# Pacing of the last two blocks' token scatters on the Pool queue

A Trainium2 kernel in raw Bass, reviewed for correctness before it was run.

## The reference

~~~python
import numpy as np
import jax
import jax.numpy as jnp
def _softmax(x, axis=-1):
    return jax.nn.softmax(x, axis=axis)
def _gelu(x):
    return jax.nn.gelu(x, approximate=True)
def _silu(x):
    return jax.nn.silu(x)
def _sigmoid(x):
    return jax.nn.sigmoid(x)
def _layernorm(x, axis=-1, eps=1e-05):
    m = jnp.mean(x, axis=axis, keepdims=True)
    v = jnp.var(x, axis=axis, keepdims=True)
    return (x - m) / jnp.sqrt(v + eps)
def _scatter_add(tgt, idx, src, axis=0):
    return tgt.at[idx].add(src)
def _segment_sum(src, seg, n):
    return jax.ops.segment_sum(src, seg, n)
kernel_name = 'mk_sandwich_d1_jaxref_r8_27681c'
def setup_inputs(seed: int=0):
    np.random.seed(seed)
    _w = jnp.asarray
    def _L0_attn_setup():
        import jax, jax.numpy as jnp
        import numpy as np
        BLOCK = 32
        NUM_HEADS = 16
        HEAD_DIM = 128
        FP4_GRID = jnp.array([0.0, 0.5, 1.0, 1.5, 2.0, 3.0, 4.0, 6.0], dtype=jnp.float32)
        def quantize_to_mxfp4(w, block_size=BLOCK):
            D, F = w.shape
            blocks = w.reshape(D // block_size, block_size, F)
            amax = jnp.max(jnp.abs(blocks), axis=1)
            e = jnp.floor(jnp.log2(jnp.maximum(amax, 1e-12) / 6.0))
            scale = jnp.exp2(e)
            v = blocks / scale[:, None, :]
            idx = jnp.argmin(jnp.abs(jnp.abs(v)[..., None] - FP4_GRID), axis=-1)
            codes = jnp.sign(v) * FP4_GRID[idx]
            return (codes.reshape(D, F).astype(jnp.float32), scale.astype(jnp.float32))
        def _mxfp4_matmul(x, codes, scales, block_size=BLOCK):
            w = codes * jnp.repeat(scales, block_size, axis=0)
            return x @ w
        key = jax.random.key(seed)
        ks = jax.random.split(key, 9)
        B, S, D = (2, 256, 256)
        feat = NUM_HEADS * HEAD_DIM
        x = jax.random.normal(ks[0], (B, S, D), dtype=jnp.float32)
        def make_w(k, din, dout):
            w = jax.random.normal(k, (din, dout), dtype=jnp.float32) * (1.0 / np.sqrt(din))
            return quantize_to_mxfp4(w, BLOCK)
        wq_codes, wq_scales = make_w(ks[1], D, feat)
        wk_codes, wk_scales = make_w(ks[2], D, feat)
        wv_codes, wv_scales = make_w(ks[3], D, feat)
        wo_codes, wo_scales = make_w(ks[4], feat, D)
        bq = jnp.zeros((feat,), jnp.float32)
        bk = jnp.zeros((feat,), jnp.float32)
        bv = jnp.zeros((feat,), jnp.float32)
        bo = jnp.zeros((D,), jnp.float32)
        return {'x': x, 'wq_codes': wq_codes, 'wq_scales': wq_scales, 'bq': bq, 'wk_codes': wk_codes, 'wk_scales': wk_scales, 'bk': bk, 'wv_codes': wv_codes, 'wv_scales': wv_scales, 'bv': bv, 'wo_codes': wo_codes, 'wo_scales': wo_scales, 'bo': bo}
    _L0_attn_in = _L0_attn_setup()
    def _L0_ffn_setup():
        import jax, jax.numpy as jnp
        import numpy as np
        TOP_K = 6
        N_GROUP = 8
        TOPK_GROUP = 3
        CAPACITY = 96
        RSF = 1.0
        key = jax.random.key(seed)
        ks = jax.random.split(key, 8)
        B, S, H = (1, 512, 256)
        E, M = (64, 176)
        MS = 352
        sc = 0.02
        return {'hidden_states': jax.random.normal(ks[0], (B, S, H), jnp.float32), 'gate_weight': jax.random.normal(ks[1], (E, H), jnp.float32) * sc, 'Wg': jax.random.normal(ks[2], (E, M, H), jnp.float32) * sc, 'Wu': jax.random.normal(ks[3], (E, M, H), jnp.float32) * sc, 'Wd': jax.random.normal(ks[4], (E, H, M), jnp.float32) * sc, 'Sg': jax.random.normal(ks[5], (MS, H), jnp.float32) * sc, 'Su': jax.random.normal(ks[6], (MS, H), jnp.float32) * sc, 'Sd': jax.random.normal(ks[7], (H, MS), jnp.float32) * sc}
    _L0_ffn_in = _L0_ffn_setup()
    _d = {'L0_attn_x': _L0_attn_in['x'], 'L0_attn_wq_codes': _L0_attn_in['wq_codes'], 'L0_attn_wq_scales': _L0_attn_in['wq_scales'], 'L0_attn_bq': _L0_attn_in['bq'], 'L0_attn_wk_codes': _L0_attn_in['wk_codes'], 'L0_attn_wk_scales': _L0_attn_in['wk_scales'], 'L0_attn_bk': _L0_attn_in['bk'], 'L0_attn_wv_codes': _L0_attn_in['wv_codes'], 'L0_attn_wv_scales': _L0_attn_in['wv_scales'], 'L0_attn_bv': _L0_attn_in['bv'], 'L0_attn_wo_codes': _L0_attn_in['wo_codes'], 'L0_attn_wo_scales': _L0_attn_in['wo_scales'], 'L0_attn_bo': _L0_attn_in['bo'], 'L0_ffn_gate_weight': _L0_ffn_in['gate_weight'], 'L0_ffn_Wg': _L0_ffn_in['Wg'], 'L0_ffn_Wu': _L0_ffn_in['Wu'], 'L0_ffn_Wd': _L0_ffn_in['Wd'], 'L0_ffn_Sg': _L0_ffn_in['Sg'], 'L0_ffn_Su': _L0_ffn_in['Su'], 'L0_ffn_Sd': _L0_ffn_in['Sd']}
    _x0 = _d['L0_attn_x']
    _d['L0_attn_x'] = jax.random.normal(jax.random.fold_in(jax.random.key(seed), 1), (16, 256, 256), dtype=_x0.dtype)
    del _x0
    return _d
def reference(L0_attn_x, L0_attn_wq_codes, L0_attn_wq_scales, L0_attn_bq, L0_attn_wk_codes, L0_attn_wk_scales, L0_attn_bk, L0_attn_wv_codes, L0_attn_wv_scales, L0_attn_bv, L0_attn_wo_codes, L0_attn_wo_scales, L0_attn_bo, L0_ffn_gate_weight, L0_ffn_Wg, L0_ffn_Wu, L0_ffn_Wd, L0_ffn_Sg, L0_ffn_Su, L0_ffn_Sd):
    def _L0_attn_ref(x, wq_codes, wq_scales, bq, wk_codes, wk_scales, bk, wv_codes, wv_scales, bv, wo_codes, wo_scales, bo):
        import jax, jax.numpy as jnp
        import numpy as np
        BLOCK = 32
        NUM_HEADS = 16
        HEAD_DIM = 128
        FP4_GRID = jnp.array([0.0, 0.5, 1.0, 1.5, 2.0, 3.0, 4.0, 6.0], dtype=jnp.float32)
        def quantize_to_mxfp4(w, block_size=BLOCK):
            D, F = w.shape
            blocks = w.reshape(D // block_size, block_size, F)
            amax = jnp.max(jnp.abs(blocks), axis=1)
            e = jnp.floor(jnp.log2(jnp.maximum(amax, 1e-12) / 6.0))
            scale = jnp.exp2(e)
            v = blocks / scale[:, None, :]
            idx = jnp.argmin(jnp.abs(jnp.abs(v)[..., None] - FP4_GRID), axis=-1)
            codes = jnp.sign(v) * FP4_GRID[idx]
            return (codes.reshape(D, F).astype(jnp.float32), scale.astype(jnp.float32))
        def _mxfp4_matmul(x, codes, scales, block_size=BLOCK):
            w = codes * jnp.repeat(scales, block_size, axis=0)
            return x @ w
        B, S, D = x.shape
        q = _mxfp4_matmul(x, wq_codes, wq_scales) + bq
        k = _mxfp4_matmul(x, wk_codes, wk_scales) + bk
        v = _mxfp4_matmul(x, wv_codes, wv_scales) + bv
        q = q.reshape(B, S, NUM_HEADS, HEAD_DIM)
        k = k.reshape(B, S, NUM_HEADS, HEAD_DIM)
        v = v.reshape(B, S, NUM_HEADS, HEAD_DIM)
        scores = jnp.einsum('bqhd,bkhd->bhqk', q, k) / jnp.sqrt(jnp.float32(HEAD_DIM))
        attn = jax.nn.softmax(scores, axis=-1)
        out = jnp.einsum('bhqk,bkhd->bqhd', attn, v).reshape(B, S, NUM_HEADS * HEAD_DIM)
        return _mxfp4_matmul(out, wo_codes, wo_scales) + bo
    def _L0_ffn_ref(hidden_states, gate_weight, Wg, Wu, Wd, Sg, Su, Sd):
        import jax, jax.numpy as jnp
        import numpy as np
        TOP_K = 6
        N_GROUP = 8
        TOPK_GROUP = 3
        CAPACITY = 96
        RSF = 1.0
        B, S, H = hidden_states.shape
        E, M, _ = Wg.shape
        K, NG, TG, C = (TOP_K, N_GROUP, TOPK_GROUP, CAPACITY)
        x = hidden_states.reshape(-1, H)
        T = x.shape[0]
        logits = x.astype(jnp.float32) @ gate_weight.astype(jnp.float32).T
        scores = jax.nn.softmax(logits, axis=-1)
        group_scores = scores.reshape(T, NG, E // NG).max(axis=-1)
        _, gidx = jax.lax.top_k(group_scores, TG)
        gmask = jnp.zeros((T, NG), scores.dtype).at[jnp.arange(T)[:, None], gidx].set(1.0)
        smask = jnp.repeat(gmask, E // NG, axis=1)
        tmp_scores = jnp.where(smask > 0, scores, 0.0)
        topk_w, topk_i = jax.lax.top_k(tmp_scores, K)
        topk_w = topk_w * RSF
        flat = topk_i.reshape(-1)
        oh = jax.nn.one_hot(flat, E, dtype=jnp.int32)
        pos = jnp.sum(jnp.cumsum(oh, axis=0) * oh, axis=-1) - 1
        slot = flat * C + jnp.minimum(pos, C - 1)
        tok = jnp.arange(T * K) // K
        buf = jnp.zeros((E * C, H), x.dtype).at[slot].set(x[tok]).reshape(E, C, H)
        g = jnp.einsum('ech,emh->ecm', buf, Wg)
        u = jnp.einsum('ech,emh->ecm', buf, Wu)
        out = jnp.einsum('ecm,ehm->ech', jax.nn.silu(g) * u, Wd).reshape(E * C, H)
        yk = out[slot].reshape(T, K, H)
        y = jnp.sum(yk * topk_w[..., None].astype(yk.dtype), axis=1)
        shared = jax.nn.silu(x @ Sg.T) * (x @ Su.T) @ Sd.T
        return (y + shared).reshape(B, S, H)
    x = L0_attn_x
    x = x + _layernorm(_L0_attn_ref(_layernorm(x, axis=-1), L0_attn_wq_codes, L0_attn_wq_scales, L0_attn_bq, L0_attn_wk_codes, L0_attn_wk_scales, L0_attn_bk, L0_attn_wv_codes, L0_attn_wv_scales, L0_attn_bv, L0_attn_wo_codes, L0_attn_wo_scales, L0_attn_bo), axis=-1)
    x = x + _layernorm(_L0_ffn_ref(_layernorm(x, axis=-1), L0_ffn_gate_weight, L0_ffn_Wg, L0_ffn_Wu, L0_ffn_Wd, L0_ffn_Sg, L0_ffn_Su, L0_ffn_Sd), axis=-1)
    return x
_drawn_inputs = setup_inputs
def setup_inputs(seed=0):
    import zlib
    import numpy as np
    out = dict(_drawn_inputs(seed))
    spreads = {'L0_attn_bq': (0.0, 0.1),
     'L0_attn_bk': (0.0, 0.1),
     'L0_attn_bv': (0.0, 0.1),
     'L0_attn_bo': (0.0, 0.1)}
    factors = {}
    for name, (base, spread) in spreads.items():
        noise = np.random.default_rng([zlib.crc32(name.encode()), seed]).standard_normal(out[name].shape)
        drawn = base * np.exp(spread * noise) if base else spread * noise
        out[name] = jnp.asarray(drawn.astype(out[name].dtype))
    for name, factor in factors.items():
        out[name] = (out[name] * factor).astype(out[name].dtype)
    return out
~~~

## The kernel before

This version passed the check below.

Parts that the change does not touch are left out, as marked.

~~~python
from contextlib import ExitStack
import concourse.bass as bass
from concourse import mybir
F32 = mybir.dt.float32
F16 = mybir.dt.float16
U32 = mybir.dt.uint32
I32 = mybir.dt.int32
ALU = mybir.AluOpType
ACT = mybir.ActivationFunctionType
AX = mybir.AxisListType.X
NP = 8
NH = 16
NI = NP * NH
NU = 2 * NI
D = 256
E = 64
CAP = 96
NST = 8
W_AT = (0, 0, 1, 2, 2, 3, 4, 5, 5, 6, 7, 7, 8, 9, 11, 12, 13, 13, 13, 14, 15, 16, 16, 17)
W_LEAD = (1, 1, 2)
CHECK_AT = (0, 1, 1, 2, 2, 2, 3, 3, 4, 5, 5, 5, 8, 8, 8, 9, 9, 10, 12, 12, 12, 14, 15, 15, 15, 16, 16, 17, 18, 19, 19,
 19)
FLAG_AT = 19
BRANCH_AT = 24
SCALE = 128.0 ** -0.5
SX, SW, SV, SP_, SO = 4.0, 4.0, 2.0, 64.0, 128.0
SG, SA = 64.0, 64.0
GROUPS = (6, 7, 0, 1, 2, 3, 4, 5)
BATCH = ((0, 1), (2, 3), (4, 5, 6), (7, 8, 9), (10, 11, 12), (13, 14, 15))
MIXED = (9, 11, 13, 15)
PLAIN = [i for i in range(16) if i not in MIXED]
AHEAD = 2
REPEATS = 8
DIRECT = (8, 10, 12, 14)
POOL_LAST = ("s0 s1 s2 s3 s4 s5 s6 s7 x0 x1 s9 x2 s11 x3 s13 x4 s15 x5 x6 x7 "
             "x8 x10 x12 x14").split()
SUMMED = [int(n[1:]) for n in POOL_LAST if n[0] == "s"]
S95, SO95 = 1024.0, 64.0
SL = S95 * SO95
DVE_LAST = "b0 b1 b2 b3 b4 v9 b5 v11 v13 v15".split()
EPS = 1e-5
RSQRT_MAGIC = float(0x5F3759DF)
FAR = 1.0e6
ROW = D + E + 1
NRING = 18
LATE = 6
INTO = {2: ("U", 18), 8: ("U", 19), 14: ("U", 20), 20: ("D", 6), 26: ("U", 21), 32: ("U", 22), 38: ("U",
        23), 44: ("D", 7)}
INTO.update({46 + 2 * g: ("W", g) for g in range(8)})
NB = 6
NBZ, BUF_ZERO_AT = CAP * E // 256, 20
NA = 112
NYZ, Y_ZERO_AT = 2 * (2 * NP - LATE), 68
NPT = 3
ORDER = {'pe': ([('S', 0), ('S', -1), ('Q', -2), ('V', -6), ('K', -2), ('PV', 4), ('WO', 6), ('bg', 0)],
# ... lines 56 to 62 left out
PAIRS = ("Q", "K", "V")
def lags(who, name):
    return [lag for part in ORDER[who] for n, lag in part if n == name]
FIRST = {n: max([1] + [(1 - lag) // 2 for who in ORDER for lag in lags(who, n)]) for n in PAIRS}
FIRST["V"] = max(FIRST["V"], 3)
FIRST.update({"O": 0})
WO_LAG = max(lags("pe", "WO"))
TAIL_AT = 2 * ((max(WO_LAG, max(lags("act", "O")), max(lags("dve", "O"))) - 3 + 1) // 2)
# ... lines 71 to 89 left out
TURN_X = (12, 16)
X_SHIFT = 4
TURN_P = (21, 23)
SHARED_AT = (214, 215, 216, 217)
PE_AT = (24, 32)
STORE_AT = (22, 25)
PROLOGUE = {"act": "wxwwxwxww", "dve": "xxxxxxxxxxxxxxxxxwxwxwwww"}
KEEP_AT = (30, 39)
PLACE = {'x': {'dve': ((1, 2), (2, 3), (2, 4), (3, 2), (5, 1), (5, 2), (5, 4), (6, 2), (6, 5), (6, 6), (7, 2), (8, 3),
# ... lines 99 to 119 left out
TAIL_ORDER = {'pe': 'U3 U4 D0 U5 U6 U7 c39 U8 c44 U9 D1 U10 c64 U11 D2 U12 U13 U14 c73 U15 D3 U16 U17 D4 D5',
# ... lines 121 to 124 left out
       'h10 s12 y4 h11 h12 s13 s14 s15 h13 y5 h14 h15 s16 y6 y7 s17 h16 h17 y8 y9 y10 y11'}
def tail_work(who, chain, work):
    for name in TAIL_ORDER[who].split():
        if name[0] == "c":
            chain(int(name[1:]))
        else:
            work[name[0]](int(name[1:]))
STEPS = ("U", "D", "s", "h", "a", "l", "hi_w", "lo_w")
DRAIN = {
    ("pe", 256): [("U", 0), ("PV", 4), ("bg", 0)],
    ("pe", 257): [("PV", 4), ("WO", 7), ("WO", 6), ("U", 1), ("bg", 0)],
    ("pe", 258): [("PV", 4), ("bg", 0)],
    ("pe", 259): [("PV", 4), ("WO", 7), ("WO", 6), ("U", 2), ("bg", 0)],
    ("act", 253): ORDER["act"][1] + [("hi_w", 0), ("hi_w", 1)],
    ("act", 255): [("bg", 0), ("P", 1), ("bg", 0), ("O", 5), ("P", 0), ("s", 0), ("hi_w", 2), ("bg", 0)],
    ("act", 257): [("bg", 0), ("bg", 0), ("O", 5), ("hi_w", 3), ("h", 0), ("s", 1), ("bg", 0), ("bg", 0), ("bg", 0)],
    ("dve", 254): [("max", 0), ("O", 6), ("max", -1), ("lo_w", 0), ("lo_w", 1), ("recip", 0), ("bg", 0), ("scale", 0),
                   ("bg", 0)],
    ("dve", 256): [("bg", 0), ("O", 6), ("bg", 0), ("a", 0), ("bg", 0), ("lo_w", 2), ("bg", 0)],
    ("dve", 258): [("bg", 0), ("O", 6), ("bg", 0), ("lo_w", 3), ("bg", 0), ("bg", 0), ("a", 1), ("bg", 0)],
}
REST = {(6, 11): 2, (6, 18): 5, (7, 3): 11, (7, 6): 12, (7, 9): 13, (7, 12): 14, (7, 15): 15, (7, 18): 16, (7, 21): 17}
LB_AT = 14
class Chain:
    def __init__(self, sem, plan):
        self.sem, self.plan, self.n = sem, plan, 0
        self.tail, self.tails = None, 0
    def step(self, engine, slot, fn, waits=(), alone=False):
        before = self.n
        self.n += 1
        if self.tail is not None and slot in (self.tail, self.tail + 101):
            slot = self.tail + self.tails
            self.tails += 1
        def run(eng):
            if not alone:
                eng.wait_ge(self.sem, before)
            for s, v in waits:
                eng.wait_ge(s, v)
            fn(eng).then_inc(self.sem, 1)
        self.plan[engine].setdefault(slot, []).append(run)
        return self.n
    def place(self, engine, fn):
        self.plan[engine].setdefault(self.tail + self.tails, []).append(fn)
        self.tails += 1
def build(nc, x, wc, wsc, wo_c, wo_s, bqkv, bo, gateT, sguT, sdT, ewT, ewd, out):
    ctx = ExitStack()
    with ctx:
        def sb(name, shape, dt=F32):
            return ctx.enter_context(nc.sbuf_tensor(name, shape, dt))
        def sem(name):
            return ctx.enter_context(nc.semaphore(name))
        bank = [ctx.enter_context(nc.psum_tensor(f"bank{i}", [128, 512], F32)) for i in range(8)]
        bS, bV, bO, bACC, bP0, bP1 = bank[0:2], bank[2], bank[3], bank[4:6], bank[6], bank[7]
        Hd = nc.dram_tensor("Hd", [4096, D], F32, kind="Internal").ap()
        Xd = nc.dram_tensor("Xd", [2048, D], F32, kind="Internal").ap()
        BUF = nc.dram_tensor("BUF", [CAP * E, ROW], F32, kind="Internal").ap()
        Y = [nc.dram_tensor(f"Y{i}", [4096, D], F32, kind="Internal").ap() for i in range(2)]
        X = sb("X", [128, 4, 4, D])
        W = sb("W", [128, 4, 2, 4096], F16)
        SCf = sb("SCf", [128, 1408])
        SSf = sb("SSf", [128, 1024])
        XN = sb("XN", [128, 4, D])
        RB = sb("RB", [128, 8192])
        RBh = RB[:, :].bitcast(F16)
        XT = RBh[:, 0:4096].rearrange("p (b l c n) -> p b l c n", b=2, l=2, c=2)
        QK = RB[:, 2048:4096].rearrange("p (b m n) -> p b m n", b=2, m=2)
        V = RBh[:, 8192:16384].rearrange("p (b l t n) -> p b l t n", b=2, l=2, t=4)
        P = sb("P", [128, 2, 512])
        PH = sb("PH", [128, 2, 2, 512], F16)
        PT = sb("PT", [128, 2, 2, 2, 2, 128], F16)
        O = sb("O", [128, 2, 512], F16)
        A = sb("A", [128, 4, D])
        RT = sb("RT", [128, 2, 4, ROW])
        HT = sb("HT", [128, NP, 2, 2, 512], F16)
        SSh = SSf[:, :].bitcast(F16)
        PHB = [PH[:, 0, :, :], PH[:, 1, :, :], SSh[:, 0:1024].rearrange("p (l n) -> p l n", l=2)]
        PTB = [PT[:, 0, :, :, :, :], PT[:, 1, :, :, :, :],
               SSh[:, 1024:2048].rearrange("p (l t c q) -> p l t c q", l=2, t=2, c=2)]
        XH = SCf[:, 0:1024].bitcast(F16).rearrange("p (l c t n) -> p l c t n", l=2, c=2, t=4)
        AH = A[:, :, :].rearrange("p t n -> p (t n)").bitcast(F16).rearrange("p (l c t n) -> p l c t n", l=2, c=2, t=4)
        HTf = HT[:, :, :, :, :].rearrange("p g a b c -> p (g a b c)").bitcast(F32)
        stage = HTf.rearrange("p (k b n) -> p k b n", k=2, b=NST)
        SC_, SS_ = stage[:, 0, :, :], stage[:, 1, :, :]
        W95 = sb("W95", [128, 32, E])
        ident = sb("ident", [128, 128])
        tri = sb("tri", [128, 128], F16)
        ones = sb("ones", [128, 128], F16)
        bo1 = sb("bo1", [128, D])
        unused = sb("unused", [128, 512], F16)
        bqk = sb("bqk", [128, 3, NH])
        gTf = sb("gTf", [128, 2, E])
        gT = sb("gT", [128, 2, 2, E], F16)
        iota64 = sb("iota64", [128, E])
        iota8 = sb("iota8", [128, 8])
        K64 = sb("K64", [128, E])
        tid = sb("tid", [128, 32])
        nm0 = sb("nm0", [128, 4, 2])
        rs = sb("rs", [128, 4, 2])
        rr = sb("rr", [128, 4, 2])
        r64 = sb("r64", [128, 4, 2])
        st = sb("st", [128, 2, 4, 6])
        mv = sb("mv", [128, 2, 4, 2])
        nw = sb("nw", [128, 2, 4, 4])
        Af = A[:, :, :].rearrange("p t n -> p (t n)")
        ST = [st[:, k, :, :] for k in range(2)]
        MV = [mv[:, k, :, :] for k in range(2)]
        NW = [nw[:, k, :, :] for k in range(2)]
        fST = [Af[:, g * 24:(g + 1) * 24].rearrange("p (t n) -> p t n", t=4) for g in range(NP)]
        fMV = Af[:, 192:256].rearrange("p (t n) -> p t n", t=32)
        fNW = Af[:, 256:384].rearrange("p (k t) -> p k t", k=4)
        gm0 = sb("gm0", [128, 4])
# ... lines 236 to 239 left out
        Tm = sb("Tm", [128, 4, E + 2])
        gs = sb("gs", [128, 4, 8])
        g8 = sb("g8", [128, 4, 8])
        gi = sb("gi", [128, 4, 8], U32)
        geq = sb("geq", [128, 4, 3, 8])
        gk = sb("gk", [128, 4, 8])
        t8 = sb("t8", [128, 4, 8])
        Tr = sb("Tr", [128, 4, E + 2])
        M = sb("M", [128, 4, E], F16)
        MC = sb("MC", [128, E], F16)
        Ms = sb("Ms", [128, E])
        L = sb("L", [128, E])
        Ls = sb("Ls", [128, E])
        C1 = sb("C1", [128, 4, E])
        Lt = C1
        lowsum = C1[:, 0, 0:32]
        low1, low2 = Ms[:, 32:33], Ms[0:1, 33:34]
        low3 = Ms[0:1, 34:35].bitcast(U32)
        c8 = sb("c8", [128, 4, 8])
        ix = sb("ix", [128, 2, 4, 8], U32)
        zrow = sb("zrow", [128, ROW])
        Wf = W[:, :, :, :].rearrange("p a b c -> p (a b c)").bitcast(F32)
        at = [0]
        def take(n, dt=F32):
            a = Wf[:, at[0]:at[0] + n]
            at[0] += n
            return a if dt == F32 else a.bitcast(dt)
        sgf = SCf[:, 0:1408].rearrange("p (m c n) -> p m c n", m=2, c=2)
        sdf = XN[:, 0:3, :]
        sgh = take(1408, F16).rearrange("p (l m c n) -> p l m c n", l=2, m=2, c=2)
        sdh = take(768, F16).rearrange("p (l j n) -> p l j n", l=2, j=3)
        sl = take(1024).rearrange("p (b n) -> p b n", b=2)
        af = take(1024).rearrange("p (b n) -> p b n", b=2)
        ah = take(3072, F16).rearrange("p (b l j n) -> p b l j n", b=2, l=2, j=3)
        yst = take(2048).rearrange("p (b t n) -> p b t n", b=2, t=4)
        shared_end = at[0]
        BE = take(NB * ROW).rearrange("p (b n) -> p b n", b=NB)
        BT = take(2 * 192).rearrange("p (b n) -> p b n", b=2)
        sl2 = take(2 * 192).rearrange("p (b n) -> p b n", b=2)
        ac2 = take(2 * 192).rearrange("p (b j n) -> p b j n", b=2, j=2)
        OW = take(4 * 256).rearrange("p (b n) -> p b n", b=4)
        OUT95 = take(256)
        EC = take(2 * 256).rearrange("p (b c m n) -> p b c m n", b=2, c=2, m=2)
        OUTH = take(256, F16).rearrange("p (l n) -> p l n", l=2)
        identS = take(128)
        LB = take(ROW)
# ... lines 286 to 289 left out
               [HTf[:, 0:2048], HTf[:, 2048:4096], Wf[:, 4224:4224 + 2048], Wf[:, 4224 + 2048:4224 + 4096]]]
        x1 = [SCf[:, 0:1024].rearrange("p (t n) -> p t n", t=4), SSf[:, 0:1024].rearrange("p (t n) -> p t n", t=4),
              XN[:, :, :], P[:, :, :].rearrange("p a (b n) -> p (a b) n", n=D)] + [X[:, g, :, :] for g in range(4)]
        def flat(a, dims):
            return a.rearrange(dims).bitcast(F32)
        HW = [HTf[:, k * 1216:(k + 1) * 1216] for k in range(5)]
        WHOLE = {**{k: RB[:, k * 1216:(k + 1) * 1216] for k in range(6)}, 6: take(1216), 7: HW[0], 8: HW[1], 9: HW[2],
                 10: SCf[:, 0:1216], 15: RT[:, 0, :, :].rearrange("p t c -> p (t c)")[:, 0:1216], 16: HW[3], 17: HW[4]}
        EG = {b: a[:, 0:704] for b, a in WHOLE.items()}
        ED = {b: a[:, 704:1216] for b, a in WHOLE.items()}
        XNf, Pf = XN[:, :, :].rearrange("p t n -> p (t n)"), P[:, :, :].rearrange("p a n -> p (a n)")
        EG[11], ED[11] = SSf[:, 0:704], XNf[:, 0:512]
        EG[12], ED[12] = Pf[:, 0:704], XNf[:, 512:1024]
        EG[13], ED[13] = flat(PH[:, :, :, :], "p b l n -> p (b l n)")[:, 0:704], flat(O[:, :, :], "p l n -> p (l n)")
        EG[14], ED[14] = flat(PT[:, :, :, :, :, :], "p b l t c q -> p (b l t c q)")[:, 0:704], Af[:, 512:1024]
        assert len(EG) == NRING and at[0] <= 16384 and 5 * 1216 <= LATE * 1024
        W95T = Wf[:, 0:2048].bitcast(F16)
        YL = {g: HTf[:, g * 1024:(g + 1) * 1024].rearrange("p (t n) -> p t n", t=4) for g in range(LATE, NP)}
        wix = sb("wix", [96, NB, 1], U32)
        lmax = sb("lmax", [64, 1])
        lix = sb("lix", [64, 1], U32)
        names = ("c0 cg cd gt S e r rs pn ph pld plp pv oh ol wo q ql k kl v vh vl xc po wm wh wl "
                 "lf lc tx th lt lh lp xr fo hd bi yi dd lb sw swh swl sg ssl saf sah sal sdn sy et ebt eg esl eac eo eow wix ec ez wt wtc wtl ids oth otl ep fv fq fa fp fd fs fn fb fx fy").split()
        s = {n: sem(f"s_{n}") for n in names + ["mx"]}
        s_x = [sem(f"s_x{i}") for i in range(4)]
        s_st = [sem(f"s_st{i}") for i in range(NST)]
        s_pt = [sem(f"s_pt{i}") for i in range(NPT)]
        s_x1 = [sem(f"s_x1{i}") for i in range(2)]
        s_sc = [sem(f"s_sc{i}") for i in range(2)]
        s_ew = [sem(f"s_ew{i}") for i in range(NRING)]
        s_be = [sem(f"s_be{i}") for i in range(NB)]
        s_ya = [sem(f"s_ya{i}") for i in range(2)]
        s_o95 = [sem(f"s_o95{i}") for i in range(4)]
        s_ys = [sem(f"s_ys{i}") for i in range(2)]
        s_fl = [sem(f"s_fl{i}") for i in range(NP)]
        plan = {k: {} for k in ("pe", "act", "dve", "pool", "sp")}
        XC, PO, LC = Chain(s["xc"], plan), Chain(s["po"], plan), Chain(s["lc"], plan)
        PRO = -1
        END = NU + TAIL_AT + 3
        PO.tail = END
        def mean_var(which, at):
            return bACC[0][:, 8:16].rearrange("p (t n) -> p t n", n=2) if at is first else MV[which]
        def stats(ch, which, at, src, waits=()):
# ... lines 333 to 435 left out
        def x_jobs(bp):
# ... lines 437 to 448 left out
            if bp:
                ready = halves(XC, at, lambda c: XN[:, :, c * 128:(c + 1) * 128], lambda l, c: XH[:, l, c, :, :],
                               [(s["tx"], 32 * (bp - 1))])
                def turned(eng, l):
                    eng.wait_ge(s["xc"], ready)
                    eng.wait_ge(s["k"], 16 * (bp - 1))
                    turn_rows(eng, XT[:, bp % 2, l, :, :], XH[:, l, :, :, :], s["tx"])
# ... lines 456 to 468 left out
        def w_job(n):
# ... lines 470 to 472 left out
            def load(eng):
                if n >= NST:
                    eng.wait_ge(s["wl"], n - NST + 1)
                h = chn * 4 + c * 2
                for buf, q, o in ((SC_, wc, wo_c), (SS_, wsc, wo_s)):
# ... lines 478 to 491 left out
            def scaled(eng):
                eng.wait_ge(s_st[b], 16 * cnt)
                eng.tensor_tensor(SC_[:, b, :], SC_[:, b, :], SS_[:, b, :], ALU.mult).then_inc(s["wm"], 1)
            def high(eng):
                eng.wait_ge(s["wm"], n + 1)
                eng.activation(hi, SC_[:, b, :], ACT.Copy, scale=SW).then_inc(s["wh"], 1)
            def low(eng):
                eng.wait_ge(s["wh"], n + 1)
                eng.scalar_tensor_tensor(out=lo, in0=SC_[:, b, :], scalar=SW, in1=hi,
                                         op0=ALU.mult, op1=ALU.subtract).then_inc(s["wl"], 1)
            def check(eng):
                eng.wait_ge(s["wl"], n + 1)
                if n:
                    eng.wait_ge(s["lf"], n)
                eng.activation(unused[:, :], lo, ACT.Abs, accum_out=lowsum[:, n:n + 1]).then_inc(s["lf"], 1)
            act_at, dve_at = (slot, slot) if n < NST else (slot + W_LEAD[1], slot + W_LEAD[2])
            plan["pool"].setdefault(PRO if n < NST else slot, []).append(scaled)
# ... lines 509 to 522 left out
        def post_jobs(bp):
# ... lines 524 to 556 left out
            def store(eng, h, n=n):
                eng.wait_ge(s["po"], n)
                if bp and h == 0:
                    eng.wait_ge(s["hd"], 32 * bp)
                eng.dma_start(rows(Hd, h), RT[:, rt, 2 * h:2 * h + 2, 0:D]).then_inc(s["hd"], 16)
            def keep(eng, h, n=n):
                eng.wait_ge(s["po"], n)
                eng.dma_start(rows(Xd, h), X[:, g, 2 * h:2 * h + 2, :]).then_inc(s_x1[bp % 2], 16)
            for h in range(2):
# ... lines 566 to 569 left out
            if last:
                banks = (bP1, bO)
                def last_turn(eng, c, n=n):
                    eng.wait_ge(s["po"], n)
                    eng.wait_ge(s["ol"], NI)
                    for t in range(4):
                        r = eng.transpose(banks[c][:, t * 128:(t + 1) * 128], RT[:, rt, t, c * 128:(c + 1) * 128],
# ... lines 577 to 590 left out
            else:
                ready = halves(PO, at, lambda c: RT[:, rt, :, c * 128:(c + 1) * 128], lambda l, c: AH[:, l, c, :, :])
                def turned(eng, l):
                    eng.wait_ge(s["po"], ready)
                    if bp == 0:
                        eng.wait_ge(s["wl"], 32)
                    turn_rows(eng, HT[:, bp, l, :, :], AH[:, l, :, :, :], s["th"])
                for l in range(2):
# ... lines 599 to 662 left out
            def place_rows(eng, n=picked):
                eng.wait_ge(s["po"], n)
                eng.wait_ge(*k_read(pe_at(1)))
                pos(eng).then_inc(s["lp"], 1)
            if last:
                PO.place("pe", place_rows)
            else:
                plan["pe"].setdefault(pe_at(1), []).append(place_rows)
            PO.step("dve", at("dve"), lambda e: e.scalar_tensor_tensor(
                out=C1[:, :, :], in0=pp, scalar=-float(E), in1=K64[:, :].unsqueeze(1).broadcast_to([128, 4, E]),
                op0=ALU.mult, op1=ALU.add), [(s["lp"], bp + 1)])
            PO.step("dve", at("dve"), lambda e: e.tensor_tensor(C1[:, :, :], C1[:, :, :], M[:, :, :], ALU.mult))
            PO.step("dve", at("dve"), four(lambda e, t: e.max(c8[:, t, :], C1[:, t, :])))
            w = [(s_sc[rt], 16 * 24 * (bp // 2))] if bp >= 2 else []
            ranked = PO.step("dve", at("dve"), lambda e: e.tensor_scalar(
                ix[:, rt, :, :].rearrange("p t k -> p (t k)"), c8[:, :, :].rearrange("p t k -> p (t k)"),
                -1.0, 8192.0, ALU.mult, ALU.add), w)
            n = PO.step("dve", at("dve"), lambda e: e.scalar_tensor_tensor(
                out=W95[:, 4 * bp:4 * bp + 4, :], in0=pp, scalar=CAP - 1.5, in1=weights,
                op0=ALU.is_ge, op1=ALU.mult))
            p1_busy[pe_at(1)] = (PO.sem, n)
            for t in range(4):
                for k in range(6):
                    def scatter(eng, t=t, k=k, n=ranked):
                        if (bp, t * 6 + k) in REST:
                            eng.wait_ge(s["saf"], REST[bp, t * 6 + k])
                        eng.wait_ge(s["po"], n)
                        eng.wait_ge(s["bi"], 16 * NBZ)
                        eng.indirect_dma_start(BUF, bass.IndirectOffsetOnAxis(ap=ix[:, rt, t, k:k + 1], axis=0),
                                               RT[:, rt, t, :], None, bounds_check=(CAP - 1) * E - 1, oob_is_err=False
                                               ).then_inc(s_sc[rt], 16)
                    if last:
                        plan["pool"].setdefault(END + 100, []).append(scatter)
                    else:
                        place = at("pool")
                        plan["pool"].setdefault(place if place[0] < END else place[0], []).append(scatter)
            if not last:
                PO.step("dve", at("dve"), lambda e: e.tensor_reduce(
                    Ms[:, :], M[:, :, :].rearrange("p t e -> p e t"), AX, ALU.add))
                PO.step("dve", at("dve"), lambda e: e.tensor_tensor(MC[:, :], MC[:, :], Ms[:, :], ALU.add))
            PO.step("dve", at("dve"), lambda e: e.scalar_tensor_tensor(
                out=Lt[:, :, :], in0=tid[:, 4 * bp:4 * bp + 4].unsqueeze(2).broadcast_to([128, 4, E]), scalar=1.0,
                in1=M[:, :, :], op0=ALU.add, op1=ALU.mult))
            PO.step("dve", at("dve"), lambda e: e.tensor_reduce(
                Ls[:, :], Lt[:, :, :].rearrange("p t e -> p e t"), AX, ALU.max))
            PO.step("dve", at("dve"), lambda e: e.tensor_tensor(L[:, :], L[:, :], Ls[:, :], ALU.max))
        x_jobs(0)
# ... lines 710 to 715 left out
        LOW_READY = flag_jobs()
# ... lines 717 to 720 left out
        A_FREE = a_free[NP - 1]
        LAST = END + 101
        PO.step("pe", LAST, lambda e: e.transpose(bP1[0:E, 0:128], L[:, :], ident[:, :]))
        PO.step("dve", LAST, lambda e: e.tensor_reduce(lmax[:, :], bP1[0:E, 0:128], AX, ALU.max))
        PO_END = PO.step("dve", LAST, lambda e: e.tensor_scalar(lix[:, :], lmax[:, :], -1.0, 0.0, ALU.add, ALU.max))
        def last_tokens(eng):
            eng.wait_ge(s["po"], PO_END)
            eng.wait_ge(s["hd"], 32 * NP)
            eng.indirect_dma_start(LB[0:E, 0:D], None, Hd, bass.IndirectOffsetOnAxis(ap=lix[:, 0:1], axis=0),
                                   bounds_check=4095, oob_is_err=False).then_inc(s["lb"], 16)
        plan["pool"][END + 100].insert(LB_AT, last_tokens)
        def last_rows(eng):
            eng.wait_ge(s["lb"], 16)
            eng.wait_ge(s["po"], PO_END)
            eng.wait_ge(s["bi"], 16 * NBZ)
            eng.dma_start(BUF[(CAP - 1) * E:CAP * E, :], LB[0:E, :]).then_inc(s["dd"], 16)
        plan["sp"].setdefault(END + 101, []).append(last_rows)
        LB_ = (bACC[0], bACC[1], bV, bO, bS[0], bS[1], bP1)
        NL = len(LB_)
        root = bP0[:, 0:64].rearrange("p (k t) -> p k t", k=2)
        eps_s = grec[:, 0:1]
        MV_ = fMV
# ... lines 743 to 752 left out
        SLOTS = range(0, END)
# ... lines 754 to 762 left out
        GB = ((bV, bP0), (bS[0], bS[1]), (bV, bO))
        MT = (128, 128, 96)
        SHARED = [(sgh[:, 0, m, :, :], sgh[:, 1, m, :, :], sgf[:, m, :, :]) for m in range(2)] + [
# ... lines 766 to 770 left out
        def _(eng):
            eng.dma_start(bqk[:, :, :], bqkv).then_inc(s["cd"], 16)
            eng.dma_start(bo1[:, :], bo.rearrange("(a n) -> a n", a=1).broadcast_to([128, D])).then_inc(s["cd"], 16)
            eng.dma_start(gTf[:, :, :], gateT.rearrange("(c p) e -> p c e", p=128)).then_inc(s["gt"], 16)
            run_plan("sp", eng, PRO)
            def turn_p(w):
                eng.wait_ge(s["pld" if w % 2 == 0 else "plp"], w // 2 + 1)
                if w >= NPT:
                    eng.wait_ge(s["pv"], w - NPT + 1)
                eng.dma_start_transpose(PTB[w % NPT].rearrange("p l t c q -> p (l t c) q"),
                                        PHB[w % NPT].rearrange("p l n -> p (l n)")).then_inc(s_pt[w % NPT], 16)
            work = {"T": turn_p, "bg": lambda *a: run_plan("sp", eng, *a)}
            for slot in SLOTS:
                slot_work("sp", slot, work)
                if BUF_ZERO_AT <= slot < BUF_ZERO_AT + 2 * NBZ and slot % 2 == 0:
                    n = (slot - BUF_ZERO_AT) // 2
                    eng.wait_ge(s["S"], slot)
                    eng.wait_ge(s["cg"], 11)
                    eng.dma_start(BUF[n * 256:(n + 1) * 256, :].rearrange("(k p) c -> p k c", p=128),
                                  zrow[:, :].unsqueeze(1).broadcast_to([128, 2, ROW])).then_inc(s["bi"], 16)
                if slot in SHARED_AT:
                    m, c = divmod(SHARED_AT.index(slot), 2)
                    eng.wait_ge(s["tx"], 32 * (NP - 1))
                    eng.dma_start(sgf[:, m, c, :], sguT[m, c * 128:(c + 1) * 128, :]).then_inc(s["sw"], 16)
                if slot == 232:
                    eng.wait_ge(s["xc"], XC.n)
                    eng.dma_start(sdf[:, 0:2, :], sdT[0:256, :].rearrange("(j p) n -> p j n", p=128)
                                  ).then_inc(s["sw"], 16)
                    eng.dma_start(sdf[0:96, 2, :], sdT[256:352, :]).then_inc(s["sw"], 16)
                if Y_ZERO_AT <= slot < Y_ZERO_AT + 2 * NYZ and slot % 2 == 0:
# ... lines 801 to 803 left out
                    eng.dma_start(Y[k][r * 256:(r + 1) * 256, :].rearrange("(k p) c -> p k c", p=128),
                                  zrow[:, 0:D].unsqueeze(1).broadcast_to([128, 2, D])).then_inc(s["yi"], 16)
            eng.wait_ge(s["wo"], NU)
            def expert_weights(e):
                b = e % NRING
# ... lines 809 to 819 left out
            for e in range(3, 7):
                eng.wait_ge(s["saf"], e - 1)
                expert_weights(e)
            eng.wait_ge(s["swl"], 4)
            eng.wait_ge(s["pld"], NI)
            eng.wait_ge(s["plp"], NI)
            eng.wait_ge(s["xc"], XC.n)
            for k in range(NPT):
                eng.wait_ge(s_pt[k], 16 * len(range(k, NU, NPT)))
            eng.wait_ge(s["pv"], NU)
            eng.wait_ge(s["po"], A_FREE)
            for e in range(10, 15):
                eng.wait_ge(s["saf"], e - 5)
                expert_weights(e)
            for e in range(7, 10):
# ... lines 835 to 867 left out
            for n, g in enumerate(GROUPS):
# ... lines 869 to 871 left out
                eng.dma_start(out[g * 512:(g + 1) * 512, :].rearrange("(t p) d -> p t d", p=128), fin[g][:, 0, :, :]
                              ).then_inc(s["fo"], 16)
            eng.wait_ge(s["fo"], 16 * NP)
        @block.gpsimd
        def _(eng):
            cg = [0]
            def c(ins, wait=False):
                ins.then_inc(s["cg"], 1)
                cg[0] += 1
                if wait:
                    eng.wait_ge(s["cg"], cg[0])
            c(eng.memset(ident[:, :], 0.0), True)
            c(eng.affine_select(out=ident[:, :], in_=ident[:, :], compare_op=ALU.not_equal, fill=1.0, base=0,
# ... lines 885 to 898 left out
            def norm(w):
                eng.wait_ge(s["r"], w + 1)
                for t in range(2):
                    p = P[:, w % 2, t * 256:(t + 1) * 256]
                    r = eng.tensor_scalar(p, p, rr[:, w % 4, t:t + 1], SP_, ALU.mult, ALU.mult)
                r.then_inc(s["pn"], 1)
            def p_low_plain(w):
                eng.wait_ge(s["ph"], w + 1)
                eng.tensor_tensor(PHB[w % NPT][:, 1, :], P[:, w % 2, :], PHB[w % NPT][:, 0, :], ALU.subtract
                                  ).then_inc(s["plp"], 1)
            for u in SLOTS:
                slot_work("pool", u, {"norm": norm, "lo": p_low_plain, "bg": lambda *a: run_plan("pool", eng, *a),
# ... lines 911 to 916 left out
            for e in range(E):
# ... lines 918 to 921 left out
                eng.indirect_dma_start(Y[e % 2], bass.IndirectOffsetOnAxis(ap=wix[:, e % NB, :], axis=0),
                                       OW[0:CAP, e % 4, :], None, bounds_check=4095, oob_is_err=False,
                                       compute_op=ALU.add).then_inc(s_ya[e % 2], 16)
            def last_sum(i):
                g, h = place(i)
# ... lines 927 to 930 left out
            def last_x1(i):
# ... lines 932 to 936 left out
                else:
                    eng.wait_ge(s["po"], PO_END)
                eng.tensor_tensor(f, f, half(x1[g], h), ALU.add).then_inc(s["fx"], 1)
            for name in POOL_LAST:
                (last_sum if name[0] == "s" else last_x1)(int(name[1:]))
        @block.tensor
        def _(eng):
            PASS = ((0, 0), (0, 1), (1, 0))
            def passes(w, low):
                return [p for p in PASS if low or p[w] == 0]
            def proj_qk(i, m, low):
# ... lines 948 to 950 left out
                if bp == 0:
                    eng.wait_ge(s["wl"], w_ready[(m, h // 4, 1)])
                if m == 0:
                    eng.wait_ge(s["ql"], i)
                else:
                    eng.wait_ge(s["kl"], i)
                    for w in p1_read(i):
                        eng.wait_ge(*w)
# ... lines 959 to 965 left out
            def proj_v(j, low):
# ... lines 967 to 969 left out
                if bp == 0:
                    eng.wait_ge(s["wl"], w_ready[(2, hg, 1)])
                eng.wait_ge(s["vl"], j)
                k, n = 0, 2 * len(passes(1, low))
                for c in range(2):
# ... lines 975 to 980 left out
            def scores(u):
                i, q = u // 2, u % 2
                if q == 0:
                    eng.wait_ge(s["ql"], i + 1)
                    eng.wait_ge(s["kl"], i + 1)
                if u >= 2:
                    eng.wait_ge(s["e"], u - 1)
# ... lines 988 to 991 left out
                r.then_inc(s["S"], 1)
            def pv(u):
                i, q = u // 2, u % 2
                h = i % NH
                if u % 8 == 0:
                    eng.wait_ge(s["vl"], 4 * (i // 4 + 1))
                eng.wait_ge(s_pt[u % NPT], 16 * (u // NPT + 1))
                eng.wait_ge(s["ol"], i)
                k = 0
                for kc in range(2):
                    for a, b in PASS:
# ... lines 1003 to 1005 left out
                        k += 1
                r.then_inc(s["pv"], 1)
            def proj_o(u, low):
                i, q = u // 2, u % 2
                bp, h = i // NH, i % NH
                if bp == 0:
                    eng.wait_ge(s["wl"], w_ready[(3, h // 4, 1)])
                if h == 0 and bp:
                    eng.wait_ge(s["po"], acc_free[(bp - 1, q)])
                eng.wait_ge(s["ol"], i + 1)
                n = len(passes(1, low))
                for t in range(2):
                    for k, (a, b) in enumerate(passes(1, low)):
                        r = eng.matmul(bACC[q][:, t * 256:(t + 1) * 256], O[:, a, q * 256 + t * 128:q * 256 + (t + 1) * 128],
                                       W[:, 3, b, h * 256:(h + 1) * 256], start=(h == 0 and t == 0 and k == 0),
                                       stop=(h == NH - 1 and k == n - 1), skip_group_check=True)
                r.then_inc(s["wo"], 1)
            run_plan("pe", eng, PRO)
            for i in range(FIRST["Q"]):
# ... lines 1025 to 1029 left out
            def shared_up(k):
                g, j = divmod(k, 3)
                M_ = MT[j]
                if k == 0:
                    eng.wait_ge(s["swl"], 2)
                    eng.wait_ge(s["vl"], NI)
                    eng.wait_ge(s["ql"], NI)
                if k == 1:
                    eng.wait_ge(s["e"], NU)
                if k == 3 * LATE:
                    eng.wait_ge(s["ol"], NI)
                if k >= 2:
                    eng.wait_ge(s["saf"], k if k >= 3 * LATE else k - 1)
                if j == 0:
                    eng.wait_ge(*ht_ready[g])
# ... lines 1045 to 1066 left out
            def shared_down(g):
# ... lines 1068 to 1070 left out
                for t in range(4):
                    if t % 2 == 0:
                        if g == 0:
                            eng.wait_ge(s["po"], acc_free[(NP - 1, t // 2)])
                        else:
                            eng.wait_ge(s["sy"], 2 * (g - 1) + t // 2 + 1)
# ... lines 1077 to 1084 left out
            def w95_turn(g):
                if g == 0:
                    eng.wait_ge(s["sy"], 2 * NP)
                    eng.wait_ge(s["po"], PO_END)
                if g >= 2:
                    eng.wait_ge(s["wtc"], g - 1)
# ... lines 1091 to 1105 left out
            def e_up(e):
# ... lines 1107 to 1111 left out
                else:
                    eng.wait_ge(s["saf"], 3 * LATE)
                for m in range(2):
                    for c in range(2):
# ... lines 1116 to 1123 left out
            def e_down(e):
# ... lines 1125 to 1129 left out
                else:
                    eng.wait_ge(s["po"], PO_END)
                for j, n in enumerate((NA, 96)):
                    r = eng.matmul(bP1[0:CAP, 0:256], ac2[0:n, e % 2, j, :],
                                   ED[b][0:n, j * 256:(j + 1) * 256], start=(j == 0), stop=(j == 1))
                r.then_inc(s["eo"], 1)
            for e in range(E + 2):
# ... lines 1137 to 1142 left out
                if e in INTO:
                    pe_piece[INTO[e][0]](INTO[e][1])
            eng.wait_ge(s["wtc"], NP)
            eng.wait_ge(s["wtl"], NP)
            eng.wait_ge(s["ids"], 1)
            def last_part(i, part):
# ... lines 1149 to 1171 left out
            LATER = [i for i in range(2 * NP) if place(i)[0] >= LATE]
# ... lines 1173 to 1185 left out
        def _(eng):
            def q_out(i):
# ... lines 1188 to 1191 left out
                if i == 0:
                    eng.wait_ge(s["c0"], 2)
                eng.activation(QK[:, i % 2, 0, :], bP0[:, :], ACT.Identity, bias=bqk[:, 0, h:h + 1],
                               scale=SCALE / (SX * SW)).then_inc(s["ql"], 1)
            def v_high(j):
                eng.wait_ge(s["v"], j + 1)
                if j >= 8:
                    eng.wait_ge(s["pv"], 8 * (j // 4 - 1))
                eng.activation(V[:, j // 4 % 2, 0, j % 4, :], bV[:, :], ACT.Copy, scale=SV / (SX * SW)
                               ).then_inc(s["vh"], 1)
            run_plan("act", eng, PRO)
            for i in range(FIRST["Q"]):
# ... lines 1204 to 1206 left out
            def o_high(i):
                h = i % NH
                eng.wait_ge(s["pv"], 2 * i + 2)
                if i >= 1:
                    eng.wait_ge(s["wo"], 2 * i)
                eng.activation(O[:, 0, :], bO[:, :], ACT.Identity, bias=bqk[:, 2, h:h + 1]
                               ).then_inc(s["oh"], 1)
# ... lines 1214 to 1508 left out
def kernel(**inputs):
# ... lines 1510 to 1533 left out
    args = [nc.dram_tensor(k, a.shape, _mybir.dt.from_np(a.dtype), kind="ExternalInput").ap()
            for k, a in arrays.items()]
    out = nc.dram_tensor("out_0", (4096, 256), _mybir.dt.float32, kind="ExternalOutput").ap()
# ... lines 1537 to 1540 left out
~~~

## The change

The scatters of the last two token blocks used to be held back at nine points by waits on the shared expert's progress semaphore `saf`, looked up in the `REST` table. The change removes that table. Each scatter of blocks 6 and 7 now follows a short Pool instruction that copies zeros into a scratch tile, and Pool waits for that instruction to finish. This spaces the indirect DMAs evenly and no longer ties Pool to the shared expert's progress.

~~~diff
--- before.py
+++ after.py
@@ -142,9 +142,9 @@
                    ("bg", 0)],
     ("dve", 256): [("bg", 0), ("O", 6), ("bg", 0), ("a", 0), ("bg", 0), ("lo_w", 2), ("bg", 0)],
     ("dve", 258): [("bg", 0), ("O", 6), ("bg", 0), ("lo_w", 3), ("bg", 0), ("bg", 0), ("a", 1), ("bg", 0)],
 }
-REST = {(6, 11): 2, (6, 18): 5, (7, 3): 11, (7, 6): 12, (7, 9): 13, (7, 12): 14, (7, 15): 15, (7, 18): 16, (7, 21): 17}
+PAUSE_FROM = NP - 2
 LB_AT = 14
 class Chain:
     def __init__(self, sem, plan):
         self.sem, self.plan, self.n = sem, plan, 0
@@ -210,8 +210,9 @@
         tri = sb("tri", [128, 128], F16)
         ones = sb("ones", [128, 128], F16)
         bo1 = sb("bo1", [128, D])
         unused = sb("unused", [128, 512], F16)
+        pause, pauses = unused[:, :].rearrange("p (k n) -> p k n", k=2), [0]
         bqk = sb("bqk", [128, 3, NH])
         gTf = sb("gTf", [128, 2, E])
         gT = sb("gT", [128, 2, 2, E], F16)
         iota64 = sb("iota64", [128, E])
@@ -257,8 +258,9 @@
         low3 = Ms[0:1, 34:35].bitcast(U32)
         c8 = sb("c8", [128, 4, 8])
         ix = sb("ix", [128, 2, 4, 8], U32)
         zrow = sb("zrow", [128, ROW])
+        still = zrow[:, 0:D].unsqueeze(1).broadcast_to([128, 2, D])
         Wf = W[:, :, :, :].rearrange("p a b c -> p (a b c)").bitcast(F32)
         at = [0]
         def take(n, dt=F32):
             a = Wf[:, at[0]:at[0] + n]
@@ -307,9 +309,9 @@
         YL = {g: HTf[:, g * 1024:(g + 1) * 1024].rearrange("p (t n) -> p t n", t=4) for g in range(LATE, NP)}
         wix = sb("wix", [96, NB, 1], U32)
         lmax = sb("lmax", [64, 1])
         lix = sb("lix", [64, 1], U32)
-        names = ("c0 cg cd gt S e r rs pn ph pld plp pv oh ol wo q ql k kl v vh vl xc po wm wh wl "
+        names = ("pause c0 cg cd gt S e r rs pn ph pld plp pv oh ol wo q ql k kl v vh vl xc po wm wh wl "
                  "lf lc tx th lt lh lp xr fo hd bi yi dd lb sw swh swl sg ssl saf sah sal sdn sy et ebt eg esl eac eo eow wix ec ez wt wtc wtl ids oth otl ep fv fq fa fp fd fs fn fb fx fy").split()
         s = {n: sem(f"s_{n}") for n in names + ["mx"]}
         s_x = [sem(f"s_x{i}") for i in range(4)]
         s_st = [sem(f"s_st{i}") for i in range(NST)]
@@ -683,10 +685,12 @@
             p1_busy[pe_at(1)] = (PO.sem, n)
             for t in range(4):
                 for k in range(6):
                     def scatter(eng, t=t, k=k, n=ranked):
-                        if (bp, t * 6 + k) in REST:
-                            eng.wait_ge(s["saf"], REST[bp, t * 6 + k])
+                        if bp >= PAUSE_FROM:
+                            eng.tensor_scalar(pause, still, 1.0, 0.0, ALU.mult, ALU.add).then_inc(s["pause"], 1)
+                            pauses[0] += 1
+                            eng.wait_ge(s["pause"], pauses[0])
                         eng.wait_ge(s["po"], n)
                         eng.wait_ge(s["bi"], 16 * NBZ)
                         eng.indirect_dma_start(BUF, bass.IndirectOffsetOnAxis(ap=ix[:, rt, t, k:k + 1], axis=0),
                                                RT[:, rt, t, :], None, bounds_check=(CAP - 1) * E - 1, oob_is_err=False
~~~

## The check

The check is the build for the chip, then a run in the instruction-level simulator with its race detector on. The run must end, and the outputs must be finite and agree with the reference within bounds. The ways it can end:

A. it passes
B. a data race: two accesses to the same memory (SBUF, PSUM or DRAM) that nothing orders, a PSUM bank conflict among them
C. a semaphore race: a wait that different increments can meet, or an increment or clear that is not ordered with a wait and can change what the wait sees
D. deadlock or hang: instructions wait on each other for ever, whether the build finds the cycle, the simulator stops, or the run times out
E. NaN or inf turns up in an output or on the way
F. wrong values: finite, but they differ from the reference by more than the check allows
G. a read of memory that was never written or still holds another tile's data, or an access out of bounds
H. the build refuses the kernel: no space, an operand or instruction that the hardware rules do not allow, or a check of the builder such as low-precision accumulation
I. the chip stops the program with an error

## The review, before the run

**Scratch tile `unused` (least trusted place).** The pause writes `pause`, a view of `unused`. In the shown code the other writer is ACT's `check`: `eng.activation(unused[:, :], lo, ACT.Abs, accum_out=lowsum[:, n:n + 1])`. The pause has no wait on `lf`, so the order must be transitive.
- The checks are chained to each other by `eng.wait_ge(s["lf"], n)`, so only the last of the 32 matters.
- That instruction also writes `lowsum`, which is `C1[:, 0, 0:32]`. Block 0's routing steps on DVE overwrite `C1` in the PO chain. The earlier version passed the race detector, so the last check is already ordered before that overwrite.
- `ranked` comes after the `C1` steps, and block 0's scatters on Pool wait `eng.wait_ge(s["po"], n)` for it. The first pause is in block 6, far behind on the same queue. The path is check → `C1` write → `po` → Pool → pause.
- The remaining doubt is a use of `unused` in code left out. Its shape and dtype match `lo` exactly, and no shown alias covers it.

**Source `zrow`.** Pool fills it during setup. The Trainium skill's GPSIMD reference says that program order alone does not order the Q7 cores, so a semaphore path is needed. SP waits `cg` 11 before the BUF-zeroing DMAs that read `zrow`, and those raise `bi`. Every scatter waits `bi` at 16*NBZ = 384, which is all 24 DMAs. Block 0's scatters therefore order the memset before any pause. Later DMAs from `zrow` only read it.

**Pause against pause.** Each instruction increments `pause` by one, and Pool then waits for the running total. The write to scratch is complete before the next pause starts. `pauses[0]` advances when the instruction is emitted, so out-of-order placement in `plan` cannot spoil the count. There are 2 blocks × 4 × 6 = 48 pauses, and the final value is 48. Pool is the only incrementer and the only waiter. Each increment precedes its wait in the queue, so no wait can hang. The shown Pool slot loop emits each closure in its slots once.

**What the removed `saf` waits ordered.** The scatter reads `RT` and `ix` and writes BUF. It keeps its `po` and `bi` waits, and the shared expert writes none of these three.
- `last_tokens`, inserted at index 14, writes `LB` over old output-projection weights. By offset, `LB` is Wf 14598–14919, inside `W[:, 3]`. It still waits for `PO_END`, which follows block 7's consumption of all output projections.
- The later expert loop depends on `e_up`, which waits `saf` at 3*LATE = 18. That is stronger than the old largest value, 17.
- Reuse of `ix` is still held by the unchanged wait on `s_sc[rt]` at 16*24*(bp//2), and `s_sc` gets the same increments.
- Removing waits cannot create a cycle.

**Block 7 list.** `plan["pool"][END + 100].insert(LB_AT, last_tokens)` still indexes a list of 24 scatters. The pauses live inside the closures, so index 14 is unchanged.

**Shapes and legality.** `pause` is [128, 2, 256] F16. `still` is `zrow[:, 0:D]` broadcast to [128, 2, 256] F32. Both are in SBUF and start at partition 0. The same `tensor_scalar` form with two scalars already runs on Pool in `norm`. There is no accumulation, and the written zeros are finite and never consumed in the shown code.

**Resources.** There is no new SBUF tensor. The shown lists give 81 named semaphores plus 59 in arrays, 140 in all, against the 256 on the core, of which some are reserved.

**Numerics.** Routing, indices, row data and BUF layout are untouched. Pool may contend with DVE for the shared SBUF port pair, which costs time only.

Chances: A 88%, B 5%, C 1%, D 2%, E 0.5%, F 1%, G 1%, H 1%, I 0.5%.

Forecast: A

## The result

The version passed the check.

## An earlier try

An earlier version of this change failed with a data race:

~~~text
RaceCondition: Serialization hazard (Pool instruction with Q7 core 2 reading SBUF partitions 32-47 then Pool instruction with Q7 core 0 reading SBUF partitions 32-47): the earlier instruction is Pool instruction #603 and engine Pool is only synchronized with Pool instructions through #602 when the current instruction issues; two Q7 cores both reading, or both writing, the same 16 SBUF partitions at the same time can corrupt data and hang the Pool engine (seen on trn2 hardware). Make the Pool engine wait for the earlier instruction's completion before it issues the current one.
Earlier instruction:
I-3150 :  PL TensorTensor wait:S[s_ph]>=256 out=[dt.float16@PH_set+512:[[2048, 128], [1, 512]]] in=[dt.float32@P_set+512:[[1024, 128], [1, 512]], dt.float16@PH_set:[[2048, 128], [1, 512]]] op=AluOpType.subtract  update:S[s_plp]++1
Current instruction:
I-3167 :  PL TensorScalarPtr out=[dt.float32@unused_set+8192:[[256, 1], [1, 256]]] in=[dt.float32@zrow_set+10272:[[321, 1], [1, 256]], 1, 0] op0=AluOpType.mult reverse0=False op1=AluOpType.add reverse1=False apply_transpose=False is_tensor_scalar_addr=False is_scalar_tensor_tensor=False is_tensor_tensor_scan=False negate_second_output=False 
~~~

From that version to this one:

~~~diff
--- before.py
+++ after.py
@@ -205,19 +205,19 @@
         HTf = HT[:, :, :, :, :].rearrange("p g a b c -> p (g a b c)").bitcast(F32)
         stage = HTf.rearrange("p (k b n) -> p k b n", k=2, b=NST)
         SC_, SS_ = stage[:, 0, :, :], stage[:, 1, :, :]
         W95 = sb("W95", [128, 32, E])
         ident = sb("ident", [128, 128])
         tri = sb("tri", [128, 128], F16)
         ones = sb("ones", [128, 128], F16)
         bo1 = sb("bo1", [128, D])
         unused = sb("unused", [128, 512], F16)
-        pause = unused[:, :].bitcast(F32)
+        pause, pauses = unused[:, :].rearrange("p (k n) -> p k n", k=2), [0]
         bqk = sb("bqk", [128, 3, NH])
         gTf = sb("gTf", [128, 2, E])
         gT = sb("gT", [128, 2, 2, E], F16)
         iota64 = sb("iota64", [128, E])
         iota8 = sb("iota8", [128, 8])
         K64 = sb("K64", [128, E])
         tid = sb("tid", [128, 32])
         nm0 = sb("nm0", [128, 4, 2])
         rs = sb("rs", [128, 4, 2])
@@ -253,18 +253,19 @@
         Ls = sb("Ls", [128, E])
         C1 = sb("C1", [128, 4, E])
         Lt = C1
         lowsum = C1[:, 0, 0:32]
         low1, low2 = Ms[:, 32:33], Ms[0:1, 33:34]
         low3 = Ms[0:1, 34:35].bitcast(U32)
         c8 = sb("c8", [128, 4, 8])
         ix = sb("ix", [128, 2, 4, 8], U32)
         zrow = sb("zrow", [128, ROW])
+        still = zrow[:, 0:D].unsqueeze(1).broadcast_to([128, 2, D])
         Wf = W[:, :, :, :].rearrange("p a b c -> p (a b c)").bitcast(F32)
         at = [0]
         def take(n, dt=F32):
             a = Wf[:, at[0]:at[0] + n]
             at[0] += n
             return a if dt == F32 else a.bitcast(dt)
         sgf = SCf[:, 0:1408].rearrange("p (m c n) -> p m c n", m=2, c=2)
         sdf = XN[:, 0:3, :]
         sgh = take(1408, F16).rearrange("p (l m c n) -> p l m c n", l=2, m=2, c=2)
@@ -303,19 +304,19 @@
         EG[12], ED[12] = Pf[:, 0:704], XNf[:, 512:1024]
         EG[13], ED[13] = flat(PH[:, :, :, :], "p b l n -> p (b l n)")[:, 0:704], flat(O[:, :, :], "p l n -> p (l n)")
         EG[14], ED[14] = flat(PT[:, :, :, :, :, :], "p b l t c q -> p (b l t c q)")[:, 0:704], Af[:, 512:1024]
         assert len(EG) == NRING and at[0] <= 16384 and 5 * 1216 <= LATE * 1024
         W95T = Wf[:, 0:2048].bitcast(F16)
         YL = {g: HTf[:, g * 1024:(g + 1) * 1024].rearrange("p (t n) -> p t n", t=4) for g in range(LATE, NP)}
         wix = sb("wix", [96, NB, 1], U32)
         lmax = sb("lmax", [64, 1])
         lix = sb("lix", [64, 1], U32)
-        names = ("c0 cg cd gt S e r rs pn ph pld plp pv oh ol wo q ql k kl v vh vl xc po wm wh wl "
+        names = ("pause c0 cg cd gt S e r rs pn ph pld plp pv oh ol wo q ql k kl v vh vl xc po wm wh wl "
                  "lf lc tx th lt lh lp xr fo hd bi yi dd lb sw swh swl sg ssl saf sah sal sdn sy et ebt eg esl eac eo eow wix ec ez wt wtc wtl ids oth otl ep fv fq fa fp fd fs fn fb fx fy").split()
         s = {n: sem(f"s_{n}") for n in names + ["mx"]}
         s_x = [sem(f"s_x{i}") for i in range(4)]
         s_st = [sem(f"s_st{i}") for i in range(NST)]
         s_pt = [sem(f"s_pt{i}") for i in range(NPT)]
         s_x1 = [sem(f"s_x1{i}") for i in range(2)]
         s_sc = [sem(f"s_sc{i}") for i in range(2)]
         s_ew = [sem(f"s_ew{i}") for i in range(NRING)]
         s_be = [sem(f"s_be{i}") for i in range(NB)]
@@ -680,20 +681,21 @@
                 -1.0, 8192.0, ALU.mult, ALU.add), w)
             n = PO.step("dve", at("dve"), lambda e: e.scalar_tensor_tensor(
                 out=W95[:, 4 * bp:4 * bp + 4, :], in0=pp, scalar=CAP - 1.5, in1=weights,
                 op0=ALU.is_ge, op1=ALU.mult))
             p1_busy[pe_at(1)] = (PO.sem, n)
             for t in range(4):
                 for k in range(6):
                     def scatter(eng, t=t, k=k, n=ranked):
                         if bp >= PAUSE_FROM:
-                            for half in (0, 32):
-                                eng.tensor_scalar(pause[half:half + 1, :], zrow[half:half + 1, 0:D], 1.0, 0.0, ALU.mult, ALU.add)
+                            eng.tensor_scalar(pause, still, 1.0, 0.0, ALU.mult, ALU.add).then_inc(s["pause"], 1)
+                            pauses[0] += 1
+                            eng.wait_ge(s["pause"], pauses[0])
                         eng.wait_ge(s["po"], n)
                         eng.wait_ge(s["bi"], 16 * NBZ)
                         eng.indirect_dma_start(BUF, bass.IndirectOffsetOnAxis(ap=ix[:, rt, t, k:k + 1], axis=0),
                                                RT[:, rt, t, :], None, bounds_check=(CAP - 1) * E - 1, oob_is_err=False
                                                ).then_inc(s_sc[rt], 16)
                     if last:
                         plan["pool"].setdefault(END + 100, []).append(scatter)
                     else:
                         place = at("pool")
~~~

## Why

**Pause against an earlier Pool instruction.** The earlier try decides this place. Its pause touched single rows, `zrow[half:half + 1, 0:D]` with `half` 0 and 32, and had no semaphore. In the reported instruction the output offset is 8192 with row step 256, and the input offset is 10272 with row step 321. Both give partition 32, so it is the `half = 32` copy.

The earlier instruction in the message waits for `S[s_ph]>=256`; at least the `half = 0` copy stands between the two in the queue. That is `p_low_plain` with `w = 255`, the last of NU = 256. It covers 128 partitions, so core 2 reads partitions 32-47 for it. The tool has core 0 reading those partitions for the one-row copy. Two cores reading the same 16 partitions with no wait between them was the fault.

The present pause is `eng.tensor_scalar(pause, still, ...)`. Both views cover partitions 0 to 127 from partition 0, as `p_low_plain` does. Each core then stays on its own 16 partitions, which is the ownership the Trainium skill's "GPSIMD Engine Reference" gives for ordinary compute.

The added wait cannot be what closes the reported pair, because it stands after the pause, and the message has Pool synchronized only through #602, one short of `p_low_plain`, when the pause issues. The shape closes that pair. Keeping the one-row copies and adding one wait after both of them would leave the pair open (not run).

**Pause against what follows.** `.then_inc(s["pause"], 1)`, `pauses[0] += 1` and `eng.wait_ge(s["pause"], pauses[0])` stand in that order inside the closure. The k-th pause raises the count to k, and Pool waits for k. Two blocks of 4 × 6 scatters give 48 increments and 48 waits. The count is taken when the closure runs, so plan order cannot disturb it. Raising `pauses[0]` after the wait would make the k-th wait ask for k − 1, so it would not cover the pause just issued (not run).

**`unused`.** ACT's `check` writes the same bytes and also writes `lowsum`, a view of `C1`. The checks are chained by `eng.wait_ge(s["lf"], n)`. Block 0's DVE steps overwrite `C1` before `ranked`, and block 0's scatters on Pool wait `eng.wait_ge(s["po"], n)` for it. The version before the change passed, so `check` was already ordered before that overwrite. Pauses begin only at block 6.

**`zrow`.** The zeroing DMAs on SP wait `s["cg"]` at 11 and raise `bi`. Every scatter waits `eng.wait_ge(s["bi"], 16 * NBZ)`, that is 384 for 24 DMAs. Block 0's scatters therefore put the fill behind Pool's queue before the first pause. In the shown code all later uses of `zrow` are reads.

**Removed `saf` waits.** The scatter keeps its `po` and `bi` waits, and the `s_sc` wait before `ix` is rewritten is unchanged. `last_tokens` waits `PO_END` itself, and `insert(LB_AT, last_tokens)` still indexes a list of 24 closures, because the pauses sit inside them. Removing waits adds no cycle, and the pause's own wait depends only on an instruction just before it in the same queue.

**Numbers.** The pause writes zeros to scratch, and no shown code consumes them afterwards. Routing and row data are untouched.

**Not settled.** No run shows the full-width pause without its wait, so whether the wait is needed for the check is open. Uses of `unused` in lines left out are vouched for only by the pass. Nothing shows whether the pauses space the scatters as intended.

## On a chip

The pass rests on the simulator's model of which Q7 core serves which partitions. For full-width instructions from partition 0 the argument under Why takes it to agree with the ownership cited there; for the one-row copy the tool names core 0 on partitions 32-47, which that page gives to core 2. The tool message says that the hazard class it refused was seen on trn2 hardware. The pause reads SBUF on Pool, so by the Trainium skill's "SBUF — State Buffer" it can block, or be blocked by, Vector instructions that use the shared port pair. That affects timing, and no chip run is shown.

## The review in hindsight

The forecast was right, and the decisive steps hold. They are the transitive path "check → `C1` write → `po` → Pool → pause", the `cg` and `bi` path for `zrow`, and the count of 48 increments against 48 waits.

There is one real gap. The review ordered pauses against each other ("The write to scratch is complete before the next pause starts") but never against a different Pool instruction that is ahead of a pause and not yet waited for, such as `p_low_plain`. The earlier try failed exactly there.

The review cited the rule about Q7 cores only for the fill of `zrow`, as a write followed by a read. The tool also refuses two reads by different cores. The fact that closes the gap does appear under shapes, "Both are in SBUF and start at partition 0", but only as a legality point. Comparing the partition range of `pause` with that of `P[:, w % 2, :]` would have turned it into the needed argument.

## What to carry to other kernels

When an instruction is added to the Pool queue, compare its partition range with those of the earlier Pool instructions that Pool has not yet waited for, as well as checking its buffers. A short instruction that starts at a partition other than 0 can be served by another Q7 core than a full-width one, and the race detector refuses even two reads of the same 16 partitions by different cores with no wait between them.
